# Start-up schedule of the first chunk across the scalar, vector and tensor engines, and the placement of the reciprocals inside the filter loop

A Trainium2 kernel in raw Bass, reviewed for correctness before it was run.

## The reference

~~~python
import numpy as np
import jax
import jax.numpy as jnp
def _softmax(x, axis=-1):
    return jax.nn.softmax(x, axis=axis)
def _gelu(x):
    return jax.nn.gelu(x, approximate=True)
def _silu(x):
    return jax.nn.silu(x)
def _sigmoid(x):
    return jax.nn.sigmoid(x)
def _layernorm(x, axis=-1, eps=1e-05):
    m = jnp.mean(x, axis=axis, keepdims=True)
    v = jnp.var(x, axis=axis, keepdims=True)
    return (x - m) / jnp.sqrt(v + eps)
def _scatter_add(tgt, idx, src, axis=0):
    return tgt.at[idx].add(src)
def _segment_sum(src, seg, n):
    return jax.ops.segment_sum(src, seg, n)
kernel_name = 'mk_prb_d1_jaxref_r8_a6d265'
def setup_inputs(seed: int=0):
    np.random.seed(seed)
    _w = jnp.asarray
    def _L0_attn_setup():
        import jax, jax.numpy as jnp
        import numpy as np
        DIM = 128
        HEADS = 16
        DIM_HEAD = DIM // HEADS
        LATENT = DIM // 4
        SCALE = DIM_HEAD ** (-0.5)
        key = jax.random.key(seed)
        ks = jax.random.split(key, 8)
        B, S = (2, 256)
        init = lambda k, shape, fan_in: jax.random.normal(k, shape, jnp.float32) * fan_in ** (-0.5)
        return {'x': jax.random.normal(ks[0], (B, S, DIM), jnp.float32), 'Wq': init(ks[1], (DIM, DIM), DIM), 'bq': jnp.zeros((DIM,), jnp.float32), 'Wl': init(ks[2], (DIM, LATENT), DIM), 'bl': jnp.zeros((LATENT,), jnp.float32), 'Wk': init(ks[3], (LATENT, DIM), LATENT), 'bk': jnp.zeros((DIM,), jnp.float32), 'Wv': init(ks[4], (LATENT, DIM), LATENT), 'bv': jnp.zeros((DIM,), jnp.float32), 'Wo': init(ks[5], (DIM, DIM), DIM), 'bo': jnp.zeros((DIM,), jnp.float32)}
    _L0_attn_in = _L0_attn_setup()
    def _L0_ffn_setup():
        import jax, jax.numpy as jnp
        import numpy as np
        H = 8
        QD = 32
        HALF = QD // 2
        DIMS = (32, 32)
        TOPK = 16
        DTK = 4
        EPS_BN = 1e-05
        EPS_NORM = 1e-12
        def _l2norm(x):
            n = jnp.linalg.norm(x, axis=-1, keepdims=True)
            return x / jnp.maximum(n, EPS_NORM)
        key = jax.random.key(seed)
        ks = jax.random.split(key, 6)
        B, S, D, O, E = (2, 64, 128, 128, 128)
        hidden_states = jax.random.normal(ks[0], (B, S, D), jnp.float32)
        Wq = jax.random.normal(ks[1], (D, H * QD), jnp.float32) * 0.02
        bq = jnp.zeros((H * QD,), jnp.float32)
        bn_gamma = jnp.ones((QD,), jnp.float32)
        bn_beta = jnp.zeros((QD,), jnp.float32)
        sub_key0 = jax.random.normal(ks[2], (DIMS[0], HALF), jnp.float32) * 0.02
        sub_key1 = jax.random.normal(ks[3], (DIMS[1], HALF), jnp.float32) * 0.02
        expert_down = jax.random.normal(ks[4], (E, D), jnp.float32) * 0.02
        expert_up = jax.random.normal(ks[5], (E, O), jnp.float32) * 0.02
        return {'hidden_states': hidden_states, 'Wq': Wq, 'bq': bq, 'bn_gamma': bn_gamma, 'bn_beta': bn_beta, 'sub_key0': sub_key0, 'sub_key1': sub_key1, 'expert_down': expert_down, 'expert_up': expert_up}
    _L0_ffn_in = _L0_ffn_setup()
    _d = {'L0_attn_x': _L0_attn_in['x'], 'L0_attn_Wq': _L0_attn_in['Wq'], 'L0_attn_bq': _L0_attn_in['bq'], 'L0_attn_Wl': _L0_attn_in['Wl'], 'L0_attn_bl': _L0_attn_in['bl'], 'L0_attn_Wk': _L0_attn_in['Wk'], 'L0_attn_bk': _L0_attn_in['bk'], 'L0_attn_Wv': _L0_attn_in['Wv'], 'L0_attn_bv': _L0_attn_in['bv'], 'L0_attn_Wo': _L0_attn_in['Wo'], 'L0_attn_bo': _L0_attn_in['bo'], 'L0_ffn_Wq': _L0_ffn_in['Wq'], 'L0_ffn_bq': _L0_ffn_in['bq'], 'L0_ffn_bn_gamma': _L0_ffn_in['bn_gamma'], 'L0_ffn_bn_beta': _L0_ffn_in['bn_beta'], 'L0_ffn_sub_key0': _L0_ffn_in['sub_key0'], 'L0_ffn_sub_key1': _L0_ffn_in['sub_key1'], 'L0_ffn_expert_down': _L0_ffn_in['expert_down'], 'L0_ffn_expert_up': _L0_ffn_in['expert_up']}
    _x0 = _d['L0_attn_x']
    _d['L0_attn_x'] = jax.random.normal(jax.random.fold_in(jax.random.key(seed), 1), (16, 256, 128), dtype=_x0.dtype)
    del _x0
    return _d
def reference(L0_attn_x, L0_attn_Wq, L0_attn_bq, L0_attn_Wl, L0_attn_bl, L0_attn_Wk, L0_attn_bk, L0_attn_Wv, L0_attn_bv, L0_attn_Wo, L0_attn_bo, L0_ffn_Wq, L0_ffn_bq, L0_ffn_bn_gamma, L0_ffn_bn_beta, L0_ffn_sub_key0, L0_ffn_sub_key1, L0_ffn_expert_down, L0_ffn_expert_up):
    def _L0_attn_ref(x, Wq, bq, Wl, bl, Wk, bk, Wv, bv, Wo, bo):
        import jax, jax.numpy as jnp
        import numpy as np
        DIM = 128
        HEADS = 16
        DIM_HEAD = DIM // HEADS
        LATENT = DIM // 4
        SCALE = DIM_HEAD ** (-0.5)
        B, S, D = x.shape
        H, Dh = (HEADS, DIM_HEAD)
        q = (x @ Wq + bq).reshape(B, S, H, Dh)
        latent = x @ Wl + bl
        k = (latent @ Wk + bk).reshape(B, S, H, Dh)
        v = (latent @ Wv + bv).reshape(B, S, H, Dh)
        scores = jnp.einsum('bihd,bjhd->bhij', q, k) * SCALE
        attn = jax.nn.softmax(scores, axis=-1)
        out = jnp.einsum('bhij,bjhd->bihd', attn, v).reshape(B, S, D)
        out = out @ Wo + bo
        return out
    def _L0_ffn_ref(hidden_states, Wq, bq, bn_gamma, bn_beta, sub_key0, sub_key1, expert_down, expert_up):
        import jax, jax.numpy as jnp
        import numpy as np
        H = 8
        QD = 32
        HALF = QD // 2
        DIMS = (32, 32)
        TOPK = 16
        DTK = 4
        EPS_BN = 1e-05
        EPS_NORM = 1e-12
        def _l2norm(x):
            n = jnp.linalg.norm(x, axis=-1, keepdims=True)
            return x / jnp.maximum(n, EPS_NORM)
        B, S, D = hidden_states.shape
        q = (hidden_states @ Wq + bq).reshape(B, S, H, QD)
        mean = q.mean(axis=(0, 1, 2))
        var = q.var(axis=(0, 1, 2))
        q = (q - mean) / jnp.sqrt(var + EPS_BN) * bn_gamma + bn_beta
        q0 = _l2norm(q[..., :HALF])
        q1 = _l2norm(q[..., HALF:])
        k0 = _l2norm(sub_key0)
        k1 = _l2norm(sub_key1)
        s0 = jnp.einsum('bshq,kq->bshk', q0, k0)
        s1 = jnp.einsum('bshq,kq->bshk', q1, k1)
        ts0, ti0 = jax.lax.top_k(s0, DTK)
        ts1, ti1 = jax.lax.top_k(s1, DTK)
        comb_s = (ts0[..., :, None] + ts1[..., None, :]).reshape(B, S, H, DTK * DTK)
        comb_i = (ti0[..., :, None] * DIMS[1] + ti1[..., None, :]).reshape(B, S, H, DTK * DTK)
        top_s, pos = jax.lax.top_k(comb_s, TOPK)
        idx = jnp.take_along_axis(comb_i, pos, axis=-1)
        w = jax.nn.softmax(top_s, axis=-1)
        down = expert_down[idx]
        up = expert_up[idx]
        eh = jnp.einsum('bshkd,bsd->bshk', down, hidden_states)
        eh = jax.nn.gelu(eh, approximate=False)
        out = jnp.einsum('bshko,bshk->bso', up, eh * w)
        return out
    x = L0_attn_x
    xn = _layernorm(x, axis=-1)
    x = x + _L0_attn_ref(xn, L0_attn_Wq, L0_attn_bq, L0_attn_Wl, L0_attn_bl, L0_attn_Wk, L0_attn_bk, L0_attn_Wv, L0_attn_bv, L0_attn_Wo, L0_attn_bo) + _L0_ffn_ref(xn, L0_ffn_Wq, L0_ffn_bq, L0_ffn_bn_gamma, L0_ffn_bn_beta, L0_ffn_sub_key0, L0_ffn_sub_key1, L0_ffn_expert_down, L0_ffn_expert_up)
    return x
_drawn_inputs = setup_inputs
def setup_inputs(seed=0):
    import zlib
    import numpy as np
    out = dict(_drawn_inputs(seed))
    spreads = {'L0_attn_bq': (0.0, 0.492),
     'L0_attn_bl': (0.0, 0.1),
     'L0_attn_bk': (0.0, 0.8),
     'L0_attn_bv': (0.0, 0.1),
     'L0_attn_bo': (0.0, 0.1),
     'L0_ffn_bq': (0.0, 0.8),
     'L0_ffn_bn_gamma': (1.0, 0.6),
     'L0_ffn_bn_beta': (0.0, 0.8)}
    factors = {'L0_ffn_Wq': 8.0,
     'L0_ffn_sub_key0': 8.0,
     'L0_ffn_sub_key1': 8.0,
     'L0_ffn_expert_down': 3.389,
     'L0_ffn_expert_up': 3.475}
    for name, (base, spread) in spreads.items():
        noise = np.random.default_rng([zlib.crc32(name.encode()), seed]).standard_normal(out[name].shape)
        drawn = base * np.exp(spread * noise) if base else spread * noise
        out[name] = jnp.asarray(drawn.astype(out[name].dtype))
    for name, factor in factors.items():
        out[name] = (out[name] * factor).astype(out[name].dtype)
    return out
~~~

## The kernel before

This version passed the check below.

Parts that the change does not touch are left out, as marked.

~~~python
from contextlib import ExitStack
import numpy as np
import concourse.bass as bass
from concourse import mybir
F32 = mybir.dt.float32
BF16 = mybir.dt.bfloat16
ALU = mybir.AluOpType
ACT = mybir.ActivationFunctionType
AX = mybir.AxisListType.X
P = 128
NEG = -2.0 ** 126
C_ID, C_AVG, C_GRP = 0, 128, 256
C_ONE = C_GRP + 248
C_END = C_ONE + 32
def constants():
    c = np.zeros((P, C_END), np.float32)
    p = np.arange(P)
    c[p, C_ID + p] = 1.0
    c[:, C_AVG:C_AVG + P] = (p[:, None] % 32 == p[None, :] % 32) / 8.0
    c[p, C_GRP + 120 + p // 16] = 1.0
    c[:, C_ONE:C_END] = np.array([0x3F803F80], np.uint32).view(np.float32)
    return c
def program(nc, x, Wq, bq, Wl, bl, Wk, bk, Wv, bv, Wo, bo,
            fWq, fbq, gamma, beta, key0, key1, down, up, const, scratch, out):
    B, S, D = x.shape
    T = B * S
    NT = T // P
    CH = 512
    NC = T // CH
    TC = CH // P
    BT = S // P
    L = Wl.shape[1]
    H, DH = 16, 8
    NPAIR = H // 2
    SCALE = float(DH) ** -0.5
    VC = DH + 1
    VT = 2 * H * VC
    FH, FQ = 8, 32
    G = 2 * FH
    NK = 32
    TOP = 4
    E = down.shape[0]
    TERMS = 6
    ROWS = TERMS * DH
    PARTS = 3
    RUNS = (((0, 0, 3), (3, 0, 1), (4, 0, 2)),
            ((0, 0, 2), (2, 0, 3), (5, 0, 1)))
    RING = 4
    LAG = 11
    LN_EPS, BN_EPS, NORM_EPS = 1e-5, 1e-5, 1e-12
# ... lines 51 to 53 left out
    with ctx:
        def sb(name, shape, dt=F32):
            return ctx.enter_context(nc.sbuf_tensor(name, shape, dt))
        def sem(name):
            return ctx.enter_context(nc.semaphore(name))
# ... lines 59 to 79 left out
        x_sb = sb("x_sb", [P, NT, D])
        xnT = sb("xnT", [P, T])
        gT = xnT
        st6 = sb("st6", [P, NT, 6]); mv = sb("mv", [P, NT, 2])
        ve = sb("ve", [P, NT]); sd = sb("sd", [P, NT]); rs = sb('rs', [P, NT])
        nm = ve
        eps = sb("eps", [P, 3]); less = eps[:, 1:2]; last_row = eps[:, 2:3]
        vhat = sb("vhat", [P, VC + NT * VT])
        parts = sb("parts", [P, 2, 2, 3, CH], BF16)
# ... lines 89 to 92 left out
        QS = sb("QS", [P, RING, NPAIR, S], BF16)
        KS = sb("KS", [P, RING, NPAIR, S], BF16)
# ... lines 95 to 97 left out
        Eb = sb("Eb", [P, 4, 2 * BT * S])
        xn_sb = Eb[:, 0, :].rearrange("p (a t d) -> p a t d", a=2, t=TC)
        sq = [Eb[:, 1 - i, :].rearrange("p (r n) -> p r n", r=2) for i in range(2)]
        q32 = Eb[:, 2, :].rearrange("p (r n) -> p r n", r=2)
# ... lines 102 to 106 left out
        ysb = sb("ysb", [P, 2, BT, D])
        zeros = onT[:, 0:P // 2].bitcast(BF16)
        NH = BT * FH
        s_sb = sb("s_sb", [P, NH, 2, NK]); r_sb = sb("r_sb", [P, NH, NK])
        top8 = sb("top8", [P, NH, 2, 8]); top4 = sb("top4", [P, NH, 8])
        ZW = NK + 3 * TOP
# ... lines 113 to 127 left out
        SI = [ctx.enter_context(nc.psum_tensor(f"SI{i}", [P, 1024], F32)) for i in range(2)]
        SJ = ctx.enter_context(nc.psum_tensor("SJ", [P, 1024], F32))
        bank = [ctx.enter_context(nc.psum_tensor(f"bank{i}", [P, 512], F32)) for i in range(2)]
        psO, psM = bank[0][:, :], bank[1][:, :]
        psX = [psO, SI[1][:, 512:1024]]
        def value_bank(c):
            return psV if c < NC - 1 else psX[0]
        psQ, psK, psV = SJ[:, 0:512], SJ[:, 512:1024], SI[1][:, 0:512]
        psW = psQ
        psF = [SI[0][:, 0:512], SI[0][:, 512:1024], psM]
        psN = [psO[:, 0:P], psM[:, 0:P], psO[:, 2 * P:3 * P], psO[:, 3 * P:4 * P]]
        psB = psM
        psG = [SJ[:, 0:512], SJ[:, 512:1024]]
        psH = [psO, psM]
        psS = [SI[0][:, 0:512], SI[0][:, 512:1024]]
        psT, psC, psP = SI[0][:, 0:S], SI[1][:, 0:512], SI[0][:, 512:512 + S]
        psY = SJ[:, :].rearrange("p (t z) -> p t z", t=2)[:, :, 0:D]
        FILTER = 2
        FEAT = 3
        REPLACED = (0, 4, 8, 13, 16)
        QUARTER = {4: 0, 5: 1, 7: 2}
        HEADS = [4 * q + 2 * e + u for e in range(2) for q in range(NH // 4) for u in range(2)]
        REPLACING = [h for h in HEADS if h < FH] + [h for h in HEADS if h >= FH]
        def half(a, e):
            if len(a.shape) == 3:
                return a.rearrange("p (q e u) k -> p q e u k", e=2, u=2)[:, :, e, :, :]
            return a.rearrange("p (q e u) a k -> p q e u a k", e=2, u=2)[:, :, e, :, :, :]
        names = (
            "w0 w w2 zeros eps stats aggr std rstd nm xn xT xnT vzero vzero2 vone kone pad "
            "wl wl_ev wkv wkv_ev q q_ev k k_ev v v_ev f f_ev f_st "
            "hi_q hi_k r_q r_k mid_q mid_k lo_q lo_k spill0 spill1 "
            "kn1 kn2 kn3 kn4 kn5 krep kmm kblk dT downT "
            "ba bb bc bd bn dve_step "
            "ff sq n2 n2c n2r n2s rnT rn g g_ev "
            "si mx mh ms mt mt_ev mrow "
            "sj ex pv o_ev ct ct_ev rd on onp onT "
            "fs fs_ev t8 t4 mr z ze es fd fe "
            "zs z1e ds fp cmp sg eq2 df msk em c2 tie rk sel p0 ps p1 p2 dd fa rest "
            "pr last_pr wt wt_ev wg y y_ev fin last_fin st0 st1 xb").split()
        s = {n: sem("s_" + n) for n in names}
        s_x = [sem(f"s_x{c}") for c in range(NC)]
        s_load = [sem(f"s_load{i}") for i in range(RING)]
        VSPLIT = 5
        def v_tiles(c0, c1):
            return vhat[:, VC + c0 * TC * VT:VC + c1 * TC * VT].rearrange("p (n v) -> p n v", v=2 * VC)
        block = ctx.enter_context(nc.Block())
        NSLOT = NPAIR * B
        N0 = NSLOT - LAG
        LB = B - 1
        def second(n):
            return SJ if n <= N0 else (SJ, SI[1], SI[0])[(n - N0) % 3]
        def col(v):
            return v.rearrange("(p a) -> p a", a=1)
        def four(v):
            return col(v).unsqueeze(0).to_broadcast([4, FQ, 1])
        W0LOADS = [(cst[:, :], const), (wl_sb[:, :], Wl), (wkv_in[:, 0, :], Wk), (wkv_in[:, 1, :], Wv),
                   (vecs[0:L, 6:7], col(bl))]
        WLOADS = [(fwq_sb[:, :], fWq), (wq_sb[:, :], Wq), (vecs[:, 0:1], col(bq)), (vecs[:, 1:2], col(bk)),
# ... lines 186 to 191 left out
        NSPILL = 2 * PARTS
        NLOAD = 2 * sum(len(runs) for runs in RUNS)
        @block.sync
        def _(sp):
            for c in range(NC):
                sp.dma_start(x_sb[:, TC * c:TC * (c + 1), :], xt[:, TC * c:TC * (c + 1), :]).then_inc(s_x[c], 16)
                if c == 0:
                    for dst, src in W0LOADS:
                        sp.dma_start(dst, src).then_inc(s["w0"], 16)
                if c == 1:
                    for dst, src in WLOADS:
                        sp.dma_start(dst, src).then_inc(s["w"], 16)
            for dst, src in W2LOADS:
                sp.dma_start(dst, src).then_inc(s["w2"], 16)
            for e in range(2):
                r0 = 64 * e + ROWS
                ones = KS[r0:r0 + 2, :, :, :].rearrange("p a r n -> p (a r n)").bitcast(F32)
                sp.dma_start(ones.rearrange("p (a n) -> p a n", n=32),
                             const[0:2, C_ONE:C_END].unsqueeze(1).to_broadcast([2, RING * NPAIR * S // 64, 32])).then_inc(s["kone"], 16)
            def spill(c):
                for part, nm in enumerate(("hi_", "mid_", "lo_")):
                    for t in range(2):
                        sp.wait_ge(s[nm + "qk"[t]], c + 1)
                        sp.dma_start(scratch[t, c, :, part],
                                     parts[:, c % 2, t, part, :]).then_inc(s[f"spill{c % 2}"], 16)
            def store(b):
                if b < LB - 1:
                    sp.wait_ge(s["fin"], b + 1)
                else:
                    sp.wait_ge(s["last_fin"], b - LB + 2)
                sp.dma_start(ot[:, BT * b:BT * (b + 1), :], ysb[:, b % 2, :, :]).then_inc(s[f"st{b % 2}"], 16)
# ... lines 223 to 252 left out
            for e in range(2):
                sp.wait_ge(s[f"st{e}"], 16 * B // 2)
        @block.scalar
        def _(act):
            A = nc.scalar.activation
            def first_part(c, t):
                nm = "qk"[t]
                act.wait_ge(s[nm + "_ev"], c + 1)
                if c >= 2 and t == 0:
                    act.wait_ge(s[f"spill{c % 2}"], 16 * NSPILL * (c // 2))
                A(parts[:, c % 2, t, 0, :], q32[:, t, :], ACT.Copy).then_inc(s["hi_" + nm], 1)
            def second_part(c, t):
                nm = "qk"[t]
                act.wait_ge(s["r_" + nm], c + 1)
                A(parts[:, c % 2, t, 1, :], r32[:, t, :], ACT.Copy).then_inc(s["mid_" + nm], 1)
            def features(c, r):
                i = 2 * c + r
                act.wait_ge(s["f"], i + 1)
                A(fqT[:, r, c * CH:(c + 1) * CH], psF[i % 3], ACT.Identity, bias=vecs[:, 4 + r:5 + r]).then_inc(s["f_ev"], 1)
            def deviations(c):
                act.wait_ge(s["aggr"], c + 1)
                if c == 0:
                    act.wait_ge(s["eps"], 1)
                A(sd[:, TC * c:TC * (c + 1)], mv[:, TC * c:TC * (c + 1), 1], ACT.Sqrt, bias=eps[:, 0:1]).then_inc(s["std"], 1)
            def normalise(c):
                act.wait_ge(s["nm"], c + 1)
                if c >= 2:
                    act.wait_ge(s["xT"], c - 1)
                for t in range(TC):
                    n = TC * c + t
                    last = A(xn_sb[:, c % 2, t, :], x_sb[:, n, :], ACT.Identity, bias=nm[:, n:n + 1], scale=rs[:, n:n + 1])
                last.then_inc(s["xn"], 1)
            deviations(0)
            act.wait_ge(s["wl"], 1)
            A(wlT[:, :], psW[0:L, 0:P], ACT.Copy).then_inc(s["wl_ev"], 1)
            deviations(1)
            act.wait_ge(s["wkv"], 1)
            act.wait_ge(s["w"], NW)
            A(wkv[:, :, :], psW[:, 0:2 * D].rearrange("p (a d) -> p a d", a=2), ACT.Copy)
            A(vecs[:, 8:9], psW[:, 2 * D:2 * D + 1], ACT.Identity, bias=vecs[:, 1:2])
            A(vecs[:, 9:10], psW[:, 2 * D + 1:2 * D + 2], ACT.Identity, bias=vecs[:, 7:8]).then_inc(s["wkv_ev"], 1)
            for c in range(NC - 1):
                normalise(c + 1)
                first_part(c, 0)
                first_part(c, 1)
                features(c, 0)
                features(c, 1)
                if c + 2 < NC:
                    deviations(c + 2)
                second_part(c, 0)
                if c < NC - 2:
                    second_part(c, 1)
                if c == 4:
                    act.wait_ge(s["kn2"], 1)
                    A(keys_n[:, :, 1], keys_n[:, :, 0], ACT.Sqrt).then_inc(s["kn3"], 1)
            act.wait_ge(s["dT"], 1)
            A(downT[:, :], psX[0][:, 0:E], ACT.Copy).then_inc(s["downT"], 1)
            features(NC - 1, 0)
            features(NC - 1, 1)
            second_part(NC - 2, 1)
            first_part(NC - 1, 0)
            act.wait_ge(s["bc"], 1)
            A(bnv[:, 6:7], bnv[:, 5:6], ACT.Sqrt).then_inc(s["bd"], 1)
            first_part(NC - 1, 1)
            def filter_scores(to, e, src):
                A(half(to[:, :, :, 0:NK], e).rearrange("p q u a k -> p q (u a) k"),
                  src.rearrange("p (q g k) -> p q g k", g=4, k=NK), ACT.Copy).then_inc(s["fs_ev"], 1)
            def best_four(b, e):
                act.wait_ge(s["t8"], 2 * b + e + 1)
                if b >= 1:
# ... lines 323 to 332 left out
            for slot in range(NSLOT):
                k = slot % 8
                if FILTER <= slot < FILTER + NC:
                    c = slot - FILTER
                    if c == 0:
                        act.wait_ge(s["bn"], 1)
                        act.wait_ge(s["xT"], NC)
                    if c >= 2:
                        act.wait_ge(s["n2"], c - 1)
# ... lines 342 to 351 left out
                if b == 0 and k in (2, 3):
                    act.wait_ge(s["fs"], k - 1)
                    act.wait_ge(s["pad"], 1)
                    filter_scores(s_sb, k - 2, psM)
                if k == 2 and 1 <= b < B:
# ... lines 357 to 413 left out
                if k == 0 and 0 <= b < B:
# ... lines 415 to 417 left out
                    A(mT[:, :], psM[0:2 * H, 0:S], ACT.Copy).then_inc(s["mt_ev"], 1)
                if slot < NPAIR * B and k == (6 if slot < 8 else FEAT):
                    fb = fqT[:, :, slot // 8 * S:(slot // 8 + 1) * S]
                    A(fb, fb, ACT.Identity, bias=bnv[:, 8:9], scale=bnv[:, 7:8]).then_inc(s["ff"], 1)
# ... lines 422 to 462 left out
            best_four(LB, 0)
            best_four(LB, 1)
            for n in range(N0 + 3, N0 + 6):
                weights(n)
            outputs(2 * LB - 1)
            weights(N0 + 6)
            act.wait_ge(s["z"], B)
            A(z_sb[:, :, :], z_sb[:, :, :], ACT.Exp).then_inc(s["ze"], 1)
            for n in range(N0 + 7, N0 + 9):
                weights(n)
            outputs(2 * LB)
            weights(N0 + 9)
            weights(N0 + 10)
            heads_turned(LB - 1, psM[:, 0:S], onT)
            outputs(2 * LB + 1)
            heads_turned(LB, psP, onT_last)
        @block.tensor
        def _(pe):
            mm = nc.tensor.matmul
            turn = nc.tensor.transpose
            def project_qk(c):
                xc = xnT[:, c * CH:(c + 1) * CH]
                pe.wait_ge(s["xnT"], c + 1)
                if c >= 1:
                    pe.wait_ge(s["q_ev"], c)
                mm(psQ, wq_sb[:, :], xc, start=True, stop=True).then_inc(s["q"], 1)
                if c >= 1:
                    pe.wait_ge(s["k_ev"], c)
                mm(psK, wkv[:, 0, :], xc, start=True, stop=True).then_inc(s["k"], 1)
            def project_f(c):
                for r in range(2):
                    i = 2 * c + r
                    if i >= 3:
                        pe.wait_ge(s["f_ev"], i - 2)
                    mm(psF[i % 3], fwq_sb[:, r * P:(r + 1) * P], xnT[:, c * CH:(c + 1) * CH],
                       start=True, stop=True).then_inc(s["f"], 1)
            def project_v(c):
                xc = xnT[:, c * CH:(c + 1) * CH]
                if c == NC - 1:
                    pe.wait_ge(s["downT"], 1)
                elif c >= 1:
                    pe.wait_ge(s["v_ev"], c)
                for t in range(TC):
                    last = mm(value_bank(c)[:, t * P:(t + 1) * P], xc[:, t * P:(t + 1) * P], wkv[:, 1, :], start=True, stop=True)
                last.then_inc(s["v"], 1)
            def turn_x(c):
                pe.wait_ge(s["xn"], c + 1)
                if c >= 2:
                    pe.wait_ge(s["xnT"], c - 1)
                for t in range(TC):
                    last = turn(psX[c % 2][:, t * P:(t + 1) * P], xn_sb[:, c % 2, t, :], ident)
                last.then_inc(s["xT"], 1)
            def keep_warm(n, bank):
                for _ in range(n):
                    mm(bank, zeros, zeros.unsqueeze(1).to_broadcast([P, 4, P]), start=True, stop=True)
            pe.wait_ge(s["zeros"], 1)
            keep_warm(10, psF[0])
            pe.wait_ge(s["w0"], NW0)
            mm(psW[0:L, 0:P], wl_sb[:, :], ident, start=True, stop=True).then_inc(s["wl"], 1)
            pe.wait_ge(s["wl_ev"], 1)
            mm(psW[:, 0:2 * D], wlT[:, :], wkv_in[:, :, :].rearrange("p a d -> p (a d)"), start=True, stop=True)
            for a in range(2):
                last = mm(psW[:, 2 * D + a:2 * D + a + 1], wkv_in[:, a, :], vecs[0:L, 6:7], start=True, stop=True)
            last.then_inc(s["wkv"], 1)
            turn_x(0)
            keep_warm(3, psF[0])
            pe.wait_ge(s["w"], NW)
            pe.wait_ge(s["wkv_ev"], 1)
            def bn_mean():
                pe.wait_ge(s["ba"], 1)
                pe.wait_ge(s["f_ev"], 2 * NC)
                for r in range(2):
                    last = mm(psB[:, 0:1], avg, fmv[:, r, 0:1], start=(r == 0), stop=(r == 1))
                last.then_inc(s["ba"], 1)
            def bn_variance():
                pe.wait_ge(s["bb"], 1)
                for r in range(2):
                    last = mm(psB[:, 2:3], avg, bnv[:, 2 + r:3 + r], start=(r == 0), stop=(r == 1))
                last.then_inc(s["bb"], 1)
            for c in range(NC - 1):
                project_qk(c)
                project_f(c)
                turn_x(c + 1)
                project_v(c)
            pe.wait_ge(s["w2"], NW2)
            mm(psX[0][:, 0:E], down_sb[:, :], ident, start=True, stop=True).then_inc(s["dT"], 1)
            pe.wait_ge(s["xnT"], NC)
            project_f(NC - 1)
            project_qk(NC - 1)
            project_v(NC - 1)
            bn_mean()
            pe.wait_ge(s["q_ev"], NC)
            mm(psG[0], downT[:, :], xnT[:, 0:CH], start=True, stop=True).then_inc(s["g"], 1)
            bn_variance()
            def si(n):
                b, pr = n // NPAIR, n % NPAIR
# ... lines 559 to 562 left out
                elif n == 1:
                    pe.wait_ge(s["v_ev"], NC - 1)
                else:
                    pe.wait_ge(s["mx"], n - 1)
                for t in range(BT):
# ... lines 568 to 572 left out
            def norms(c):
# ... lines 574 to 578 left out
                elif c >= 4 and c % 2 == 0:
                    pe.wait_ge(s["n2r"], 1 if c == 4 else c // 2)
                for r in range(2):
                    at = C_GRP + 120 - G * (c % 2) - 8 * r
                    for j in range(TC):
                        last = mm(psN[c // 2][32 * j:32 * j + 32, :], cst[:, at:at + 32],
                                  sq[c % 2][:, r, j * P:(j + 1) * P], start=(c % 2 + r == 0), stop=(c % 2 + r == 2),
                                  tile_position=(0, 32 * j), skip_group_check=True)
                last.then_inc(s["n2"], 1)
            def sj(n):
# ... lines 589 to 591 left out
                if n == 0:
                    pe.wait_ge(s["kone"], 32)
                    pe.wait_ge(s["g_ev"], NC)
                elif n <= N0:
# ... lines 596 to 598 left out
                elif n == N0 + 2:
                    pe.wait_ge(s["fs_ev"], 2 * B)
                else:
                    pe.wait_ge(s["ex"], n - 2)
                for t in range(BT):
# ... lines 604 to 672 left out
            for slot in range(NSLOT):
# ... lines 674 to 680 left out
                if slot in (1, 2):
                    keep_warm(3, psO)
                if slot == FILTER + NC + 1:
                    pe.wait_ge(s["n2s"], 1)
# ... lines 685 to 687 left out
                if LAG + 1 <= slot <= LAG + 3:
                    if slot == LAG + 1:
                        pe.wait_ge(s["rn"], 1)
                    keep_warm(4, psO)
                b = (slot - LAG - 12) // 8
                if k == 7 and 0 <= b < B:
# ... lines 694 to 708 left out
                if FILTER <= slot < FILTER + NC:
                    norms(slot - FILTER)
                c = slot + 1 if slot == 0 else slot
                if slot != 1 and c < NC:
                    if c >= 2:
                        pe.wait_ge(s["g_ev"], c - 1)
                    else:
                        pe.wait_ge(s["k_ev"], NC)
                    mm(psG[c % 2], downT[:, :], xnT[:, c * CH:(c + 1) * CH], start=True, stop=True).then_inc(s["g"], 1)
                b = slot // 8 - 1
                if b == 0 and k in (1, 2):
                    if k == 1:
                        pe.wait_ge(s["kblk"], 1)
                        pe.wait_ge(s["mt_ev"], 1)
                        pe.wait_ge(s["ff"], 1)
                    else:
                        pe.wait_ge(s["fs_ev"], 1)
                    scores(0, (k - 1,), [psM, psM])
# ... lines 727 to 789 left out
        def _(dve):
            V = nc.vector
            step = [0]
            V.memset(onT[:, 0:P // 2], 0.0).then_inc(s["zeros"], 1)
            V.memset(less, -1.0)
            V.memset(eps[:, 0:1], LN_EPS).then_inc(s["eps"], 1)
            V.memset(vhat[:, VC + VSPLIT * TC * VT:], 0.0).then_inc(s["vzero2"], 1)
            dve.wait_ge(s["vzero2"], 1)
            V.memset(v_tiles(VSPLIT, NC)[:, :, DH:VC], 1.0).then_inc(s["vone"], 1)
            def chain(i):
                step[0] += 1
# ... lines 801 to 816 left out
            def v_rows(c):
                dve.wait_ge(s["v"], c + 1)
                if c == 0:
                    dve.wait_ge(s["vone"], 2)
                V.tensor_copy(v_tiles(c, c + 1)[:, :, 0:DH], value_bank(c).rearrange("p (n v) -> p n v", v=DH)).then_inc(s["v_ev"], 1)
            def moments(c):
                dve.wait_ge(s_x[c], 16)
                tiles = range(TC * c, TC * (c + 1))
                for n in tiles:
                    last = V.bn_stats(st6[:, n, :], x_sb[:, n, :])
                last.then_inc(s["stats"], 1)
            def spreads(c):
                dve.wait_ge(s["stats"], c + 1)
                for n in range(TC * c, TC * (c + 1)):
                    last = V.bn_aggr(mv[:, n, :], st6[:, n, :])
                last.then_inc(s["aggr"], 1)
            def scales(c):
                dve.wait_ge(s["std"], c + 1)
                V.reciprocal(rs[:, TC * c:TC * (c + 1)], sd[:, TC * c:TC * (c + 1)]).then_inc(s["rstd"], 1)
                dve.wait_ge(s["rstd"], c + 1)
                V.scalar_tensor_tensor(nm[:, TC * c:TC * (c + 1)], mv[:, TC * c:TC * (c + 1), 0], -1.0,
                                       rs[:, TC * c:TC * (c + 1)], ALU.mult, ALU.mult).then_inc(s["nm"], 1)
            def x_rows(c):
                dve.wait_ge(s["xT"], c + 1)
                V.tensor_copy(xnT[:, c * CH:(c + 1) * CH], psX[c % 2]).then_inc(s["xnT"], 1)
            def feature_moments(c):
                for r in range(2):
                    dve.wait_ge(s["f_ev"], 2 * c + r + 1)
                    V.bn_stats(fst[:, r, c, :], fqT[:, r, c * CH:(c + 1) * CH]).then_inc(s["f_st"], 1)
            moments(0)
            spreads(0)
            scales(0)
            dve.wait_ge(s["nm"], 1)
            for n in range(TC):
                last = V.tensor_scalar(xn_sb[:, 0, n, :], x_sb[:, n, :], rs[:, n:n + 1], nm[:, n:n + 1], ALU.mult, ALU.add)
            last.then_inc(s["xn"], 1)
            moments(1)
            x_rows(0)
            spreads(1)
            scales(1)
            moments(2)
            def bn_shift():
                dve.wait_ge(s["ba"], 2)
                chain(V.tensor_copy(bnv[:, 4:5], psB[:, 0:1]))
                chain(V.tensor_scalar(bnv[:, 10:12], fmv[:, :, 0], bnv[:, 4:5], None, ALU.subtract))
                chain(V.tensor_tensor(bnv[:, 12:14], bnv[:, 10:12], bnv[:, 10:12], ALU.mult))
                V.tensor_tensor(bnv[:, 2:4], bnv[:, 12:14], fmv[:, :, 1], ALU.add).then_inc(s["bb"], 1)
            def bn_deviation():
                dve.wait_ge(s["bb"], 2)
                V.tensor_scalar(bnv[:, 5:6], psB[:, 2:3], BN_EPS, None, ALU.add).then_inc(s["bc"], 1)
            def bn_scale():
                dve.wait_ge(s["w2"], NW2)
                V.tensor_scalar(bnv[:, 10:11], bnv[:, 4:5], -1.0, None, ALU.mult)
                dve.wait_ge(s["bd"], 1)
                chain(V.reciprocal(bnv[:, 14:15], bnv[:, 6:7]))
                chain(V.tensor_tensor(bnv[:, 7:8], bnv[:, 14:15], vecs[:, 2:3], ALU.mult))
                V.tensor_scalar(bnv[:, 8:9], bnv[:, 10:11], bnv[:, 7:8], vecs[:, 3:4], ALU.mult, ALU.add).then_inc(s["bn"], 1)
            for c in range(NC - 1):
                if c >= 1:
                    feature_moments(c - 1)
                q_ev(c)
                k_ev(c)
                if 1 <= c < NC - 2:
                    moments(c + 2)
# ... lines 881 to 891 left out
                    V.reciprocal(keys_n[:, :, 0], keys_n[:, :, 2]).then_inc(s["kn5"], 1)
            feature_moments(NC - 2)
            feature_moments(NC - 1)
            dve.wait_ge(s["f_st"], 2 * NC)
            for r in range(2):
                last = V.bn_aggr(fmv[:, r, :], fst[:, r, :, :])
            last.then_inc(s["ba"], 1)
            q_ev(NC - 1)
            bn_shift()
            k_ev(NC - 1)
            bn_deviation()
            v_rows(NC - 1)
            bn_scale()
            def inverse_squares(i):
                dve.wait_ge(s["n2"], 2 * i + 2)
                V.reciprocal(rn_t[:, i * P:(i + 1) * P], psN[i]).then_inc(s["n2r"], 1)
            def inverses(b):
                dve.wait_ge(s["ct_ev"], b)
                dve.wait_ge(s["fp"], b + 1)
                dve.wait_ge(s["fa"], b)
                if b >= 2:
                    dve.wait_ge(s["on"], b - 1)
                V.reciprocal(inverse[:, :], denominators).then_inc(s["rd"], 1)
            def replaced(b, quarter):
                dve.wait_ge(s["t4"], 2 * b + (1 if quarter == 0 else 2))
                if b >= 1:
                    dve.wait_ge(s["pr"], 4 * b)
                for i in range(REPLACED[quarter], REPLACED[quarter + 1]):
                    h = REPLACING[i]
                    last = V.match_replace(r_sb[:, h, :], top4[:, h, :], s_sb[:, h, 1, :], NEG)
                last.then_inc(s["mr"], 1)
            for slot in range(NSLOT):
                k = slot % 8
                b = slot // 8 - 1
                if slot < NPAIR * B:
                    bb, pr = slot // NPAIR, slot % NPAIR
                    if pr == 0 and bb >= 2:
                        dve.wait_ge(s["ms"], bb - 1)
                    dve.wait_ge(s["si"], slot + 1)
                    V.tensor_reduce(negm[:, bb % 2, :, :, pr].rearrange("p t e -> p e t"),
                                    SI[slot % 2][:, :].rearrange("p (e t j) -> p e t j", e=2, j=S),
                                    axis=AX, op=ALU.max, negate=True).then_inc(s["mx"], 1)
                b = slot // 8 - 1
                if slot == 1:
                    dve.wait_ge(s["kmm"], 1)
                    V.tensor_tensor(kblk[:, :, :], psM[:, 0:NK].unsqueeze(1).to_broadcast([P, 8, NK]),
                                    grp.unsqueeze(2).to_broadcast([P, 8, NK]), ALU.mult).then_inc(s["kblk"], 1)
                    V.tensor_scalar(last_row, ident[:, P - 1:P], float(FH), None, ALU.mult)
                if FILTER + 2 <= slot <= FILTER + NC and slot % 2 == 0:
                    inverse_squares((slot - FILTER - 2) // 2)
                if slot == FILTER + NC + 1:
                    dve.wait_ge(s["rnT"], 1)
                    for i in range(NC // 2):
                        last = V.tensor_copy(rn[:, 2 * TC * i:2 * TC * (i + 1), :].rearrange("p (c t) g -> p t c g", t=TC),
                                             psO[:, i * P:(i + 1) * P].rearrange("p (t c g) -> p t c g", t=TC, g=G))
                    last.then_inc(s["rn"], 1)
                if k in (2, 3) and 0 <= b < B:
                    t = k - 2
                    dve.wait_ge(s["fs_ev"], 2 * b + t + 1)
                    if b >= 1:
                        dve.wait_ge(s["sel"], b)
                        dve.wait_ge(s["t4"], 2 * b)
                    for h in HEADS[FH * t:FH * (t + 1)]:
                        for a in range(2):
                            last = V.max(top8[:, h, a, :], s_sb[:, h, a, 0:NK])
                    last.then_inc(s["t8"], 1)
                if k == 7 and b == 0:
                    dve.wait_ge(s["fp"], 1)
                    V.reciprocal(dd, both).then_inc(s["fe"], 1)
                if k in QUARTER and 0 <= b < B:
                    if k == 5 and b >= 1:
                        inverses(b)
                    replaced(b, QUARTER[k])
                if k == 0 and b >= 1:
                    replaced(b - 1, 3)
            def gated(b, src, dst):
                dve.wait_ge(s["wt"], 2 * (b + 1))
                V.tensor_tensor(dst[:, :], src, gT[:, b * S:(b + 1) * S], ALU.mult).then_inc(s["wg"], 1)
            def normalised(b, src):
                dve.wait_ge(s["ct"], b + 1)
                ct = src.rearrange("p (c r) -> p c r", r=32)[:, :, 0:2 * VC].rearrange("p c (u v) -> p c u v", u=2)
                dve.wait_ge(s["onp"], b)
                V.reciprocal(rden.rearrange("p (c u) -> p c u", u=2), ct[:, :, :, DH]).then_inc(s["rd"], 1)
                dve.wait_ge(s["rd"], b + 1)
                V.tensor_tensor(on[:, :, :].rearrange("p t (c u v) -> p (t c) u v", u=2, v=DH), ct[:, :, :, 0:DH],
                                rden.rearrange("p (c u) -> p c u", u=2).unsqueeze(3).to_broadcast([P, BT * H // 2, 2, DH]),
                                ALU.mult).then_inc(s["on"], 1)
            def with_input(b, src):
                dve.wait_ge(s["y"], b + 1)
                dve.wait_ge(s[f"st{b % 2}"], 16 * (b // 2))
                dve.wait_ge(s["xb"], 4)
                V.tensor_tensor(ysb[:, b % 2, :, :], src, x_sb[:, BT * b:BT * (b + 1), :], ALU.add).then_inc(s["last_fin"], 1)
            replaced(LB - 1, 3)
            dve.wait_ge(s["z1e"], LB)
            dve.wait_ge(s["mr"], 4 * LB)
            V.scalar_tensor_tensor(r_sb[:, :, 0:NK], r_sb[:, :, 0:NK], NEG, z_sb[:, :, 0:NK],
                                   ALU.is_equal, ALU.mult).then_inc(s["es"], 1)
            dve.wait_ge(s["tie"], LB)
            dve.wait_ge(s["t4"], 2 * LB)
            for t in range(2):
# ... lines 992 to 1069 left out
        def _(pool):
            V = nc.gpsimd
            TT = V.tensor_tensor
            V.memset(vhat[:, 0:VC + VSPLIT * TC * VT], 0.0).then_inc(s["vzero"], 1)
            pool.wait_ge(s["vzero"], 1)
            V.memset(v_tiles(0, VSPLIT)[:, :, DH:VC], 1.0).then_inc(s["vone"], 1)
            V.memset(order[:, :, :, :], 1.0)
            V.memset(top4[:, :, TOP:8], NEG).then_inc(s["pad"], 1)
            def biased(i):
                part = slice(i * NT // 4, (i + 1) * NT // 4)
                TT(x_sb[:, part, :], x_sb[:, part, :], bo_sb[:, :].unsqueeze(1).to_broadcast([P, NT // 4, D]), ALU.add)\
                    .then_inc(s["xb"], 1)
            def residues(c):
                if c == NC - 1:
                    pool.wait_ge(s["bn"], 1)
                for t, nm in enumerate(("q", "k")):
                    pool.wait_ge(s["hi_" + nm], c + 1)
                    if c >= 1:
                        pool.wait_ge(s["lo_" + nm], c)
                        pool.wait_ge(s["mid_" + nm], c)
                    TT(r32[:, t, :], q32[:, t, :], parts[:, c % 2, t, 0, :], ALU.subtract).then_inc(s["r_" + nm], 1)
                if c == NC - 1:
                    biased(0)
# ... lines 1093 to 1099 left out
            for c in range(NC):
                residues(c)
                if c == 2:
                    pool.wait_ge(s["w2"], NW2)
                    TT(keys_sq[:, :, :], keys[:, :, :], keys[:, :, :], ALU.mult).then_inc(s["kn1"], 1)
                if c == 4:
# ... lines 1106 to 1165 left out
            for slot in range(NSLOT):
# ... lines 1167 to 1172 left out
                if k == 3 and 0 <= b < B:
                    pool.wait_ge(s["t8"], 2 * b + 2)
                    pool.wait_ge(s["fs_ev"], 2 * b + 2)
                    if b == 0:
                        pool.wait_ge(s["rn"], 1)
                        pool.wait_ge(s["pad"], 1)
                    if b >= 1:
                        pool.wait_ge(s["em"], 2 * b)
# ... lines 1181 to 1221 left out
                if k == 7 and 0 <= b < B:
# ... lines 1223 to 1226 left out
                    if b == 0:
                        pool.wait_ge(s["fe"], 1)
                    else:
                        pool.wait_ge(s["rd"], b)
                    TT(a0[:, :, :], p0[:, :, :], dd.unsqueeze(2).to_broadcast([P, NH, TOP]), ALU.mult)\
# ... lines 1232 to 1281 left out
NAMES = ["L0_attn_x", "L0_attn_Wq", "L0_attn_bq", "L0_attn_Wl", "L0_attn_bl", "L0_attn_Wk", "L0_attn_bk",
         "L0_attn_Wv", "L0_attn_bv", "L0_attn_Wo", "L0_attn_bo", "L0_ffn_Wq", "L0_ffn_bq", "L0_ffn_bn_gamma",
         "L0_ffn_bn_beta", "L0_ffn_sub_key0", "L0_ffn_sub_key1", "L0_ffn_expert_down", "L0_ffn_expert_up"]
BY_HEAD = ("L0_attn_Wq", "L0_attn_bq", "L0_attn_Wk", "L0_attn_bk")
def head_order(a):
    return a.reshape(-1, 2, 2, 2, 2, 8).transpose(0, 3, 1, 4, 2, 5).reshape(a.shape)
def kernel(**inputs):
# ... lines 1289 to 1292 left out
    for name in NAMES:
        a = np.asarray(inputs[name])
        a = np.ascontiguousarray(head_order(a) if name in BY_HEAD else a)
        arrays[name] = a
        args.append(nc.dram_tensor(name, a.shape, mybir.dt.from_np(a.dtype), kind="ExternalInput").ap())
    arrays["const"] = constants()
    args.append(nc.dram_tensor("const", (P, C_END), F32, kind="ExternalInput").ap())
    shape = inputs["L0_attn_x"].shape
    args.append(nc.dram_tensor("qk_parts", (2, shape[0] // 2, 16, 3, 8, 512), BF16, kind="Internal").ap())
    args.append(nc.dram_tensor("out", shape, F32, kind="ExternalOutput").ap())
# ... lines 1303 to 1305 left out
~~~

## The change

The change shortens the start of the kernel. The first chunk's normalisation is split: VectorE does two tiles and signals `xn0`, while ScalarE does the other two in `normalise(0)` and signals `xn`. `deviations(1)` moves behind the evacuation of the folded weights, a few more warm-up matmuls fill TensorE's gaps, and the wait for `wkv_ev` moves down to the K projection, the first matmul that reads `wkv`. In the steady loop, `inverses(b)` now runs after the first `match_replace` of quarter 1 instead of in front of it.

~~~diff
--- before.py
+++ after.py
@@ -152,9 +152,9 @@
             if len(a.shape) == 3:
                 return a.rearrange("p (q e u) k -> p q e u k", e=2, u=2)[:, :, e, :, :]
             return a.rearrange("p (q e u) a k -> p q e u a k", e=2, u=2)[:, :, e, :, :, :]
         names = (
-            "w0 w w2 zeros eps stats aggr std rstd nm xn xT xnT vzero vzero2 vone kone pad "
+            "w0 w w2 zeros eps stats aggr std rstd nm xn xn0 xT xnT vzero vzero2 vone kone pad "
             "wl wl_ev wkv wkv_ev q q_ev k k_ev v v_ev f f_ev f_st "
             "hi_q hi_k r_q r_k mid_q mid_k lo_q lo_k spill0 spill1 "
             "kn1 kn2 kn3 kn4 kn5 krep kmm kblk dT downT "
             "ba bb bc bd bn dve_step "
@@ -277,21 +277,22 @@
             def normalise(c):
                 act.wait_ge(s["nm"], c + 1)
                 if c >= 2:
                     act.wait_ge(s["xT"], c - 1)
-                for t in range(TC):
+                for t in range(TC // 2 if c == 0 else 0, TC):
                     n = TC * c + t
                     last = A(xn_sb[:, c % 2, t, :], x_sb[:, n, :], ACT.Identity, bias=nm[:, n:n + 1], scale=rs[:, n:n + 1])
                 last.then_inc(s["xn"], 1)
             deviations(0)
             act.wait_ge(s["wl"], 1)
             A(wlT[:, :], psW[0:L, 0:P], ACT.Copy).then_inc(s["wl_ev"], 1)
-            deviations(1)
+            normalise(0)
             act.wait_ge(s["wkv"], 1)
             act.wait_ge(s["w"], NW)
             A(wkv[:, :, :], psW[:, 0:2 * D].rearrange("p (a d) -> p a d", a=2), ACT.Copy)
             A(vecs[:, 8:9], psW[:, 2 * D:2 * D + 1], ACT.Identity, bias=vecs[:, 1:2])
             A(vecs[:, 9:10], psW[:, 2 * D + 1:2 * D + 2], ACT.Identity, bias=vecs[:, 7:8]).then_inc(s["wkv_ev"], 1)
+            deviations(1)
             for c in range(NC - 1):
                 normalise(c + 1)
                 first_part(c, 0)
                 first_part(c, 1)
@@ -487,8 +488,10 @@
                     pe.wait_ge(s["q_ev"], c)
                 mm(psQ, wq_sb[:, :], xc, start=True, stop=True).then_inc(s["q"], 1)
                 if c >= 1:
                     pe.wait_ge(s["k_ev"], c)
+                else:
+                    pe.wait_ge(s["wkv_ev"], 1)
                 mm(psK, wkv[:, 0, :], xc, start=True, stop=True).then_inc(s["k"], 1)
             def project_f(c):
                 for r in range(2):
                     i = 2 * c + r
@@ -506,8 +509,10 @@
                     last = mm(value_bank(c)[:, t * P:(t + 1) * P], xc[:, t * P:(t + 1) * P], wkv[:, 1, :], start=True, stop=True)
                 last.then_inc(s["v"], 1)
             def turn_x(c):
                 pe.wait_ge(s["xn"], c + 1)
+                if c == 0:
+                    pe.wait_ge(s["xn0"], 1)
                 if c >= 2:
                     pe.wait_ge(s["xnT"], c - 1)
                 for t in range(TC):
                     last = turn(psX[c % 2][:, t * P:(t + 1) * P], xn_sb[:, c % 2, t, :], ident)
@@ -518,17 +523,18 @@
             pe.wait_ge(s["zeros"], 1)
             keep_warm(10, psF[0])
             pe.wait_ge(s["w0"], NW0)
             mm(psW[0:L, 0:P], wl_sb[:, :], ident, start=True, stop=True).then_inc(s["wl"], 1)
+            keep_warm(3, psF[0])
             pe.wait_ge(s["wl_ev"], 1)
             mm(psW[:, 0:2 * D], wlT[:, :], wkv_in[:, :, :].rearrange("p a d -> p (a d)"), start=True, stop=True)
             for a in range(2):
                 last = mm(psW[:, 2 * D + a:2 * D + a + 1], wkv_in[:, a, :], vecs[0:L, 6:7], start=True, stop=True)
             last.then_inc(s["wkv"], 1)
+            keep_warm(1, psF[0])
             turn_x(0)
             keep_warm(3, psF[0])
             pe.wait_ge(s["w"], NW)
-            pe.wait_ge(s["wkv_ev"], 1)
             def bn_mean():
                 pe.wait_ge(s["ba"], 1)
                 pe.wait_ge(s["f_ev"], 2 * NC)
                 for r in range(2):
@@ -846,11 +852,11 @@
             moments(0)
             spreads(0)
             scales(0)
             dve.wait_ge(s["nm"], 1)
-            for n in range(TC):
+            for n in range(TC // 2):
                 last = V.tensor_scalar(xn_sb[:, 0, n, :], x_sb[:, n, :], rs[:, n:n + 1], nm[:, n:n + 1], ALU.mult, ALU.add)
-            last.then_inc(s["xn"], 1)
+            last.then_inc(s["xn0"], 1)
             moments(1)
             x_rows(0)
             spreads(1)
             scales(1)
@@ -916,8 +922,10 @@
                 dve.wait_ge(s["t4"], 2 * b + (1 if quarter == 0 else 2))
                 if b >= 1:
                     dve.wait_ge(s["pr"], 4 * b)
                 for i in range(REPLACED[quarter], REPLACED[quarter + 1]):
+                    if quarter == 1 and i == REPLACED[1] + 1 and b >= 1:
+                        inverses(b)
                     h = REPLACING[i]
                     last = V.match_replace(r_sb[:, h, :], top4[:, h, :], s_sb[:, h, 1, :], NEG)
                 last.then_inc(s["mr"], 1)
             for slot in range(NSLOT):
@@ -958,10 +966,8 @@
                 if k == 7 and b == 0:
                     dve.wait_ge(s["fp"], 1)
                     V.reciprocal(dd, both).then_inc(s["fe"], 1)
                 if k in QUARTER and 0 <= b < B:
-                    if k == 5 and b >= 1:
-                        inverses(b)
                     replaced(b, QUARTER[k])
                 if k == 0 and b >= 1:
                     replaced(b - 1, 3)
             def gated(b, src, dst):
~~~

## The check

The check is the build for the chip, then a run in the instruction-level simulator with its race detector on. The run must end, and the outputs must be finite and agree with the reference within bounds. The ways it can end:

A. it passes
B. a data race: two accesses to the same memory (SBUF, PSUM or DRAM) that nothing orders, a PSUM bank conflict among them
C. a semaphore race: a wait that different increments can meet, or an increment or clear that is not ordered with a wait and can change what the wait sees
D. deadlock or hang: instructions wait on each other for ever, whether the build finds the cycle, the simulator stops, or the run times out
E. NaN or inf turns up in an output or on the way
F. wrong values: finite, but they differ from the reference by more than the check allows
G. a read of memory that was never written or still holds another tile's data, or an access out of bounds
H. the build refuses the kernel: no space, an operand or instruction that the hardware rules do not allow, or a check of the builder such as low-precision accumulation
I. the chip stops the program with an error

## The review, before the run

Sizes: T = 4096, NC = 8, TC = 4, B = 16, LB = 15.

**First-chunk normalisation.** VectorE writes `xn_sb[:, 0, 0:2]` and raises `xn0` once. ScalarE writes tiles 2 and 3 and raises `xn`. `turn_x(0)` waits for both. `xn` still reaches NC, from `normalise(0)` plus seven calls of `normalise(c + 1)`, so `xn >= c + 1` keeps its meaning, now with a single producer. ScalarE's reads of `rs` and `nm` are covered by `nm >= 1`. Reuse of buffer 0 by `normalise(2)` waits for `xT >= 1`, which follows both writers through TensorE. Safe.

**Start-up cycle check.** `normalise(0)` needs `nm`, which needs `std >= 1` from `deviations(0)`, earlier on ScalarE. TensorE needs `wl_ev`, also earlier on ScalarE. `deviations(1)` needs `aggr >= 2`, behind `x_rows(0)`, behind `turn_x(0)`, behind `normalise(0)`. ScalarE's `wkv` wait is met before TensorE reaches `turn_x(0)`. No cycle.

**Warm-up matmuls.** They write `psF[0]`, which only TensorE touches until `project_f(0)` starts it afresh. Safe.

**Semaphore total.** Adding `xn0` gives about 140 in all, below the 256 on the core, of which some are reserved.

**The moved `wkv_ev` wait.** For the data in `wkv` it is well placed: `mm(psK, wkv[:, 0, :], ...)` follows it, and so does `project_v(0)`. But the old wait protected a second thing. `psW = psQ`, and `psQ` is `SJ[:, 0:512]`, so the folded weights lie in the bank that the first Q projection overwrites.

ScalarE reads the folded values from that bank three times: `psW[:, 0:2 * D]` (columns 0–255), then columns 256 and 257. Only the last read raises `wkv_ev`. TensorE now issues `mm(psQ, wq_sb[:, :], xc, ...)` over all 512 columns before waiting for it.

What TensorE has waited for by then is `w >= NW` and `xnT >= 1`:
- `w` comes from the DMA queue and says nothing of ScalarE's reads. ScalarE waits for the same value before its first read, so late weights release both sides together.
- `xnT >= 1` comes from `x_rows(0)`, which waits for `xT >= 1`, hence `xn >= 1` and `xn0 >= 1`. ScalarE raises `xn` in `normalise(0)`, before the `wkv` reads in its program.
- VectorE's next link to ScalarE is `scales(1)`, waiting for `std >= 2`. That now comes after the reads, but `x_rows(0)` precedes `scales(1)`, so it gives no order.
- The `q_ev` wait applies only for `c >= 1`.

No path leads from ScalarE's reads to the Q matmul. This is an unordered write after read on the same bytes. The times are close too: after raising `xn`, ScalarE has three activations, while the other side has four transposes, one copy and the matmul. The Trainium skill's PSUM page says that a TensorE write and a ScalarE read of one bank and quadrant at once is a collision and the read can return wrong data. If the matmul wins, `wkv` receives Q values. This place deserves the least trust.

**`inverses` inside `replaced`.** `QUARTER` gives 1 only at k = 5, and `REPLACED[1] + 1` is 5, within 4..7. So each loop block with b >= 1 still calls it once, and `rd` keeps its count. The `pr >= 4 * b` wait now ahead of it was already passed at k = 4. The `t4 >= 2 * b + 2` wait is also ahead; its ScalarE producer needs `t8`, raised at k = 3. Its other wait is not shown, which leaves a small risk of a cycle. A tail call of `replaced(LB, 1)` would also add a reciprocal, but the tail is not shown. Both come long after the start-up conflict.

**Numerics.** Splitting the normalisation between engines computes the same affine form in fp32. Harmless.

Chances: A 4%, B 90%, C 1%, D 2%, E 0.5%, F 1.5%, G 0.5%, H 0.3%, I 0.2%.

Forecast: B

## The result

The version failed with a data race.

~~~text
PsumBankConflict: PSUM bank conflict (core 0): PE WRITE(SJ) and the earlier Activation READ(SJ) both use PSUM bank 4, partitions 0-31, and nothing orders them: the earlier instruction is Activation instruction #7 and engine PE is only synchronized with Activation instructions through #4. Two engines may not access one 2048-byte PSUM bank within the same 32-partition quadrant at the same time, reads included and whether or not their bytes overlap (here partitions 0-127 on Activation and 0-127 on PE): the bank is one single-ported RAM per partition and the hardware does not arbitrate. On trn2 the NEFF runs to completion and NRT reports TRAINIUM_NC_ERROR_TYPE_PSUM_COLLISION (NRT_EXEC_COMPLETED_WITH_ERR, code 1004), a colliding read can return corrupted data and a colliding Activation or DVE write is mostly dropped; measured for every pairing of a PE write, an Activation read or write and a DVE read or write in one block, clean across quadrants and across banks. Order the two with a semaphore wait, or put them on different banks. (neuron-cc's scheduler fences such pairs, in a pass concourse does not run; Tile serializes the accesses to each PSUM bank.)
Prior Instruction I-522 : ACT Activation out=[dt.float32@vecs_set+9:[[10, 128], [1, 1]]] in=[dt.float32@SJ_set+257:[[1024, 128], [1, 1]], dt.float32@vecs_set+7:[[10, 128], [1, 1]], 1, 0] func=ActivationFunctionType.Identity  update:S[s_wkv_ev]++1
Current Instruction I-1802 :  PE Matmult wait:S[s_xnT]>=1 out=[dt.float32@SJ_set:[[1024, 128], [1, 512]]] in=[dt.float32@xnT_set:[[4096, 128], [1, 512]], dt.float32@wq_sb_set:[[128, 128], [1, 128]]] start_tensor_calc=True stop_tensor_calc=True tile_size=(128, 128) tile_position=(0, 0)  update:S[s_q]++1
~~~

## The repair

A later version passed the same check. Against the failing version:

~~~diff
--- before.py
+++ after.py
@@ -483,20 +483,18 @@
             turn = nc.tensor.transpose
             def project_qk(c):
                 xc = xnT[:, c * CH:(c + 1) * CH]
                 pe.wait_ge(s["xnT"], c + 1)
                 if c >= 1:
                     pe.wait_ge(s["q_ev"], c)
                 mm(psQ, wq_sb[:, :], xc, start=True, stop=True).then_inc(s["q"], 1)
                 if c >= 1:
                     pe.wait_ge(s["k_ev"], c)
-                else:
-                    pe.wait_ge(s["wkv_ev"], 1)
                 mm(psK, wkv[:, 0, :], xc, start=True, stop=True).then_inc(s["k"], 1)
             def project_f(c):
                 for r in range(2):
                     i = 2 * c + r
                     if i >= 3:
                         pe.wait_ge(s["f_ev"], i - 2)
                     mm(psF[i % 3], fwq_sb[:, r * P:(r + 1) * P], xnT[:, c * CH:(c + 1) * CH],
                        start=True, stop=True).then_inc(s["f"], 1)
             def project_v(c):
@@ -528,18 +526,19 @@
             pe.wait_ge(s["wl_ev"], 1)
             mm(psW[:, 0:2 * D], wlT[:, :], wkv_in[:, :, :].rearrange("p a d -> p (a d)"), start=True, stop=True)
             for a in range(2):
                 last = mm(psW[:, 2 * D + a:2 * D + a + 1], wkv_in[:, a, :], vecs[0:L, 6:7], start=True, stop=True)
             last.then_inc(s["wkv"], 1)
             keep_warm(1, psF[0])
             turn_x(0)
             keep_warm(3, psF[0])
             pe.wait_ge(s["w"], NW)
+            pe.wait_ge(s["wkv_ev"], 1)
             def bn_mean():
                 pe.wait_ge(s["ba"], 1)
                 pe.wait_ge(s["f_ev"], 2 * NC)
                 for r in range(2):
                     last = mm(psB[:, 0:1], avg, fmv[:, r, 0:1], start=(r == 0), stop=(r == 1))
                 last.then_inc(s["ba"], 1)
             def bn_variance():
                 pe.wait_ge(s["bb"], 1)
                 for r in range(2):
~~~

## Which parts matter

Each of these was run through the same check:

- only the part of the repair at lines 492 to 493 (from `else:`) of the failing version: failed with a data race, as before
- only the part of the repair at lines 537 to 537 (from `def bn_mean():`) of the failing version: passed the check

## Why

**The buffer.** One PSUM bank carries two things at the start. `psQ` is `SJ[:, 0:512]`, and `psW = psQ`. TensorE forms the folded weights in `psW`, and ScalarE evacuates them to `wkv` and to two columns of `vecs`. Afterwards the first Q projection writes all 512 columns of the same bank. `SI` takes four banks of 512 fp32 columns, so `SJ` starts at bank 4, the bank the tool names.

**The lines at fault.** The earlier version had TensorE execute `pe.wait_ge(s["wkv_ev"], 1)` ahead of the projection loop. The change deleted it and put the wait into an `else:` inside `project_qk`, after `mm(psQ, wq_sb[:, :], xc, start=True, stop=True)` and before `mm(psK, ...)`. There it still guards the data in `wkv`, which the K and V matmuls read. It no longer guards the bank that the Q matmul overwrites.

**The count.** ScalarE's program begins with these instructions, counted from one:
- #1: the `Sqrt` of `deviations(0)`
- #2: the copy to `wlT`
- #3 and #4: the two tiles of `normalise(0)`, the second raising `xn`
- #5: the copy of `psW[:, 0:2 * D]`
- #6: the read of column 256
- #7: the read of column 257, which raises `wkv_ev`

The tool's prior instruction reads `SJ_set+257` and updates `s_wkv_ev`, which is #7.

The current instruction waits for `s_xnT` at 1 or more, reads `xnT` from its start and `wq_sb`, and updates `s_q`. That is the Q matmul of `project_qk(0)`.

Before it, TensorE has learned of ScalarE's progress through `wl_ev` (#2), through `xn` in `turn_x(0)` (#4) and, by way of VectorE, through `xn0` (#1). `xnT >= 1` comes from `x_rows(0)`, which waits for `xT`, and that leads back to the same #4. The wait on `w` concerns DMA. VectorE's later link, `scales(1)`, follows `x_rows(0)`. Hence "only synchronized with Activation instructions through #4". By this count #5 and #6 are unordered as well; the message names only #7.

**The repair.** It restores `pe.wait_ge(s["wkv_ev"], 1)` after the wait for `w`, ahead of the loop, so the Q matmul follows all three reads. That line alone passed the check, with the `else:` wait still in place. Removing the `else:` wait alone failed with a data race, as before. The removal is therefore tidying: once TensorE has waited ahead of the loop, the second wait adds nothing.

The restored wait is a cure, because it orders the write after the reads. It gives up only the chance of starting the Q matmul before the evacuation ends.

The split normalisation, `xn0`, the moved `deviations(1)`, the extra `keep_warm` calls and the moved `inverses(b)` all stay in the version that passed. So none of them is enough to cause the failure.

**Not settled.** The message calls the ScalarE read the earlier instruction, but the runs do not show which access would come first on a chip, nor whether the outputs would have been wrong. The printed tensors take all eight PSUM banks, so none is spare for the folded weights; putting them in `psK`, whose bank is first overwritten after the moved wait, might be another remedy; not run.

## On a chip

It can do harm on a chip: the Trainium skill's PSUM page says that a TensorE write and a ScalarE read on one bank and quadrant at the same time raise a collision error (status 1004) and that the read mostly returns wrong data. By the code, a Q matmul that ran ahead of the reads would also put Q values into `wkv` or the folded biases. Whether the two overlap in a given run depends on timing, which nothing shown measures.

## The review in hindsight

The review was right, and the deciding step was to ask what else the deleted wait had protected: "`psW = psQ`, and `psQ` is `SJ[:, 0:512]`". It then followed the waits on `w` and `xnT` back and found that the chain ended at `xn`, ahead of the three reads; its list there leaves out `wl_ev`, which reaches no further than #2. The tool's "through #4" and #7 are the same two points.

One small flaw lies in the remark on timing. It says that TensorE's side "has four transposes, one copy and the matmul", and leaves out `keep_warm(3, psF[0])`, which TensorE also issues between `turn_x(0)` and the Q matmul. That affects only how close in time the accesses are; the missing order is the same.

## What to carry to other kernels

When a wait is moved later, list every access that now runs before it, writes as well as reads. A wait on an evacuation protects both the copied data and the PSUM bank it was copied from, and an alias such as `psW = psQ` hides the second. For each access that lost its wait, follow the remaining semaphores back and see which instruction of the other engine they reach; a signal raised before that engine's reads orders nothing after them.
